# A change to a kernel

A Trainium2 kernel in raw Bass. Each change is traced through the code before it is run; then its result is given, and at the end why.

## The inputs

The reference program's inputs, by name, type and shape:

~~~text
L0_attn_x: float32 [8, 512, 256]
L0_attn_Wq: float32 [256, 256]
L0_attn_Wk: float32 [256, 256]
L0_attn_Wv: float32 [256, 256]
L0_ffn_gate_w: float32 [16, 256]
L0_ffn_w1: float32 [16, 256, 1024]
L0_ffn_w2: float32 [16, 1024, 256]
L1_attn_in_proj_w: float32 [1024, 256]
L1_attn_conv1d_w: float32 [512, 4]
L1_attn_conv1d_b: float32 [512]
L1_attn_x_proj_w: float32 [48, 512]
L1_attn_dt_proj_w: float32 [512, 16]
L1_attn_dt_proj_b: float32 [512]
L1_attn_A_log: float32 [512, 16]
L1_attn_D_param: float32 [512]
L1_attn_out_proj_w: float32 [256, 512]
L1_ffn_weight: float32 [256, 256]
L1_ffn_bias: float32 [256]
~~~

## The kernel

This version passes the check below. Parts that the changes do not touch are left out, as marked.

~~~python
from contextlib import ExitStack
import concourse.bass as bass
from concourse import mybir
F32 = mybir.dt.float32
BF16 = mybir.dt.bfloat16
I32 = mybir.dt.int32
U32 = mybir.dt.uint32
ALU = mybir.AluOpType
ACT = mybir.ActivationFunctionType
AX = mybir.AxisListType
P = 128
BATCH, SEQ, DM = 8, 512, 256
TT = SEQ // P
NT = BATCH * TT
KD = DM // P
# ... lines 16 to 19 left out
EXPERTS, HID = 16, 1024
# ... lines 21 to 25 left out
SLOT_TILES = [(s0, min(P, CAP - s0)) for s0 in range(0, CAP, P)]
EARLY = 12
DI = 512
DC = DI // P
NS = 16
# ... lines 31 to 34 left out
SCALE = HD ** -0.5
QB = 32
NBLK = DM // QB
# ... lines 38 to 41 left out
AHEAD = 4
STACKS = 12
CH = 32
BLOCKS = P // CH
# ... lines 46 to 70 stand in the diff
    nc.gpsimd.indirect_dma_start(io["dispatch"], bass.IndirectOffsetOnAxis(sb["slot"][:, t:t + 1].bitcast(U32), 0),
                                 sb["xn"][:, t, :], None, bounds_check=SLOTS - 1, oob_is_err=False).then_inc(sb["scattered"], 16)
def route_block(nc, io, sb):
    with ExitStack() as ctx:
        def buf(name, shape, dt=F32):
            return ctx.enter_context(nc.sbuf_tensor(name, shape, dt))
        def sem(name):
            return ctx.enter_context(nc.semaphore(name))
        x_in = buf("x_in", [P, NT, DM])
# ... lines 80 to 83 left out
        xn_cur = buf("xn_cur1", [P, 2, TT, DM])
# ... lines 85 to 91 left out
        work = buf("work", [P, NT, EXPERTS])
# ... lines 93 to 126 left out
        rows = zeros.shape[1] // DM * P
        ZERO_FILLS = SLOTS // rows + 1
        HALF = NT // 2
        with nc.Block() as block:
            @block.sync
            def _(sp):
# ... lines 133 to 144 left out
                for r in range(0, SLOTS, rows):
                    sp.dma_start(io["dispatch"][r:r + rows, :].rearrange("(p r) d -> p (r d)", p=P),
                                 zeros[:, :]).then_inc(zero_filled, 16)
                sp.dma_start(io["expert_out"][SLOTS:SLOTS + P, :], zeros[:, 0:DM]).then_inc(zero_filled, 16)
                sp.wait_ge(zero_filled, ZERO_FILLS * 16)
            @block.vector
            def _(dve):
# ... lines 152 to 154 left out
                def statistics(b, par, loads):
# ... lines 156 to 163 left out
                    nc.vector.tensor_scalar(rstd[:, par, :], moments[:, par, :, 1], EPS, None, ALU.add).then_inc(moments_ready, 1)
                def normalise(b, par):
                    dve.wait_ge(rstd_ready, b + 1)
                    dve.wait_ge(xn_kept, b + 1)
                    for t in range(TT):
                        n = nc.vector.tensor_scalar(xn_cur[:, par, t, :], x_in[:, b * TT + t, :], moments[:, par, t, 0:1],
                                                    rstd[:, par, t:t + 1], ALU.subtract, ALU.mult)
                    n.then_inc(xn_ready, 1)
                def choose(h):
# ... lines 173 to 177 left out
                    top_w = top[:, ts].unsqueeze(2).broadcast_to(wide)
                    rev_w = rev[:, :].unsqueeze(1).broadcast_to(wide)
                    nc.vector.tensor_tensor(work[:, ts, :], logits[:, ts, :], top_w, ALU.is_equal)
                    nc.vector.tensor_tensor(place[:, ts, :], logits[:, ts, :], top_w, ALU.subtract).then_inc(top_ready, 1)
                    dve.drain()
                    nc.vector.tensor_tensor(work[:, ts, :], work[:, ts, :], rev_w, ALU.mult)
                    dve.drain()
                    nc.vector.tensor_reduce(rank[:, ts], work[:, ts, :], AX.X, ALU.max)
                    dve.drain()
                    nc.vector.tensor_tensor(onehot[:, ts, :], rev_w, rank[:, ts].unsqueeze(2).broadcast_to(wide),
                                            ALU.is_equal).then_inc(onehot_ready, 1)
                def find_places(h):
                    ts = slice(h * HALF, (h + 1) * HALF)
                    dve.wait_ge(exp_ready, h + 1)
                    nc.vector.tensor_reduce(top[:, ts], total[:, ts, :], AX.X, ALU.add)
# ... lines 193 to 197 left out
                    if h:
                        nc.vector.tensor_tensor(total[:, HALF, :], total[:, HALF, :], carry[:, :], ALU.add)
                        dve.drain()
                    for e in range(EXPERTS):
                        nc.vector.tensor_tensor_scan(place[:, ts, e], total[:, ts, e], zero_nt[:, ts], 0.0, ALU.add, ALU.add)
# ... lines 203 to 208 left out
                    nc.vector.scalar_tensor_tensor(place[:, ts, :].rearrange("p t e -> p (t e)"),
                                                   cum_ps[:, ts, :].rearrange("p t e -> p (t e)"), -1.0,
                                                   place[:, ts, :].rearrange("p t e -> p (t e)"), ALU.add, ALU.add)
                    dve.drain()
                    nc.vector.tensor_tensor(place[:, ts, :], place[:, ts, :], onehot[:, ts, :], ALU.mult)
                    dve.drain()
                    nc.vector.tensor_reduce(slot[:, ts], place[:, ts, :], AX.X, ALU.add)
                    dve.drain()
                    nc.vector.tensor_scalar(keep[:, ts], slot[:, ts], float(CAP), None, ALU.is_lt)
                    nc.vector.scalar_tensor_tensor(slot[:, ts], rank[:, ts], -float(CAP), slot[:, ts], ALU.mult, ALU.add)
                    dve.drain()
                    nc.vector.tensor_tensor(sb["gate"][:, ts], top[:, ts], keep[:, ts], ALU.mult)
                    nc.vector.tensor_tensor(slot[:, ts], slot[:, ts], keep[:, ts], ALU.mult)
                    dve.drain()
                    nc.vector.tensor_scalar(sb["slot"][:, ts], slot[:, ts], float(SLOTS), None, ALU.add).then_inc(slots_ready, 1)
                statistics(0, 0, 16)
                with dve.Fori(0, BATCH // 2 - 1) as i:
                    for j in range(2):
                        statistics(i * 2 + (j + 1), 1 - j, i * 16 + 16 * (1 + j))
# ... lines 228 to 250 left out
            def _(act):
# ... lines 252 to 265 left out
                def exponentials(h):
                    ts = slice(h * HALF, (h + 1) * HALF)
                    act.wait_ge(top_ready, h + 1)
                    nc.scalar.activation(total[:, ts, :], place[:, ts, :], ACT.Exp).then_inc(exp_ready, 1)
# ... lines 270 to 275 left out
            def _(pe):
                pe.wait_ge(const_loaded, 64)
                def turn(b, par):
                    pe.wait_ge(xn_ready, b + 1)
                    for k in range(KD):
                        for t in range(TT):
                            m = nc.tensor.transpose(xt_ps[:, par, k, t * P:(t + 1) * P], xn_cur[:, par, t, k * P:(k + 1) * P],
                                                    sb["ident"][:, :])
                        m.then_inc(xt_done, 1)
# ... lines 285 to 309 left out
def attend_block(nc, io, sb):
    with ExitStack() as ctx:
        def buf(name, shape, dt=F32):
            return ctx.enter_context(nc.sbuf_tensor(name, shape, dt))
# ... lines 314 to 338 left out
        rows = buf("rows", [P, 2, len(SLOT_TILES), DM])
# ... lines 340 to 345 left out
        ps = ctx.enter_context(nc.psum_tensor("ps2", [P, 8, SEQ], F32))
# ... lines 347 to 401 left out
        with nc.Block() as block:
            @block.sync
            def _(sp):
# ... lines 405 to 410 left out
                def load_rows(i, e):
                    for j, (s0, n) in enumerate(SLOT_TILES):
                        sp.dma_start(rows[0:n, i, j, :], io["dispatch"][bass.ds(e * CAP + s0, n), :]).then_inc(w_loaded[i], 16)
# ... lines 414 to 475 left out
            def _(pool):
# ... lines 477 to 487 left out
                def sequence(b, more):
# ... lines 489 to 505 left out
                    nc.gpsimd.tensor_tensor(att[:, :, :], att[:, :, :], x_res[:, :, :], ALU.add).then_inc(x1_ready, 1)
# ... lines 507 to 510 left out
            def _(act):
# ... lines 512 to 517 left out
                def sequence(b, more):
# ... lines 519 to 539 left out
                    for n in range(ALL):
# ... lines 541 to 543 left out
                        nc.scalar.activation(prob[:, n % PB, :, :], ps[:, ST[n % 2]:ST[n % 2] + 2, :], ACT.Exp,
                                             scale=SCALE).then_inc(prob_ready, 1)
# ... lines 546 to 556 left out
            def _(dve):
# ... lines 558 to 581 left out
                def sequence(b, more):
                    def take_expert(i):
                        dve.wait_ge(e_done, b * 3 + i + 1)
                        for j in range(WHOLE):
                            nc.vector.tensor_copy(e_out[:, i, j, :], ps[:, E_OUT[i], j * DM:(j + 1) * DM]).then_inc(e_copied, 1)
                    def take_rest():
                        dve.wait_ge(e_done, b * 3 + 3)
                        nc.vector.tensor_copy(e_rest[:, :], ps[:, E_REST, 0:DM]).then_inc(e_copied, 1)
# ... lines 590 to 626 left out
            def _(pe):
# ... lines 628 to 656 left out
                def sequence(b, more):
                    def turn_rows(i):
                        pe.wait_ge(w_loaded[i], (b + 1) * 16 * (2 + TILES))
                        for k in range(KD):
                            for j, (s0, n) in enumerate(SLOT_TILES):
                                x = nc.tensor.transpose(ps[:, ROWS[i] + k, s0:s0 + n], rows[0:n, i, j, k * P:(k + 1) * P], sb["ident"][0:n, 0:n])
# ... lines 663 to 672 left out
                    def expert_out(i, j, hs):
                        if j == 0 and hs[0] == 0:
                            pe.wait_ge(hid_ready, (2 * b + i + 1) * HC)
                        for h in hs:
                            x = nc.tensor.matmul(ps[:, E_OUT[i], j * DM:(j + 1) * DM], hid[:, h, j * P:(j + 1) * P],
# ... lines 678 to 680 left out
                    def expert_rest(hs):
                        for h in hs:
                            for i in range(2):
                                x = nc.tensor.matmul(ps[i * REST:(i + 1) * REST, E_REST, 0:DM], hid_rest[:, i, h, :], w2[:, i, h, :],
# ... lines 685 to 718 left out
                    def weigh(k):
# ... lines 720 to 763 left out
                    for n in range(ALL):
# ... lines 765 to 769 left out
                        if n >= 4 and n % 2 == 0:
                            weigh((n - 4) // 2)
# ... lines 772 to 783 left out
                    weigh(PVS - 2)
# ... lines 785 to 787 left out
                    weigh(PVS - 1)
# ... lines 789 to 792 left out
def mix_block(nc, io, sb):
    with ExitStack() as ctx:
        def buf(name, shape, dt=F32):
            return ctx.enter_context(nc.sbuf_tensor(name, shape, dt))
# ... lines 797 to 804 left out
        a_neg = buf("a_neg", [P, DC, BLOCKS, QUADS])
        pick = buf("pick", [P, CH])
        d_par = buf("d_par", [P, DC, 1])
        d_diag = buf("d_diag", [P, DC, P])
        out_w = buf("out_w", [P, DC, DM])
        fw_t = buf("fw_t", [P, KD, DM])
# ... lines 811 to 814 left out
        e_rows = buf("e_rows", [P, TT, DM])
        x2 = buf("x2", [P, XS, TT, DM])
        stats = buf("stats3", [P, TT, 6])
        moments = buf("moments3", [P, TT, 2])
# ... lines 819 to 824 stand in the diff
        x_rows = buf("x_rows", [2 * NS + DTR, SEQ])
        inputs = buf("inputs", [P, DC, 2, SEQ])
# ... lines 827 to 843 stand in the diff
        const_loaded = sem("const_loaded3")
        set_up = sem("set_up3")
        a_exp = sem("a_exp")
        a_ready = sem("a_ready")
# ... lines 848 to 863 left out
        in_taken = sem("in_taken")
        u_ready = sem("u_ready")
        z_done = sem("z_done")
# ... lines 867 to 873 left out
        rep_loaded = [sem(f"rep_loaded_{c}") for c in range(RS)]
        dt_done = sem("dt_done")
        dt_taken = sem("dt_taken")
        log_ready = sem("log_ready")
        du_ready = sem("du_ready")
        decay_ready = sem("decay_ready")
        drive_ready = sem("drive_ready")
        state_ready = sem("state_ready")
        read_ready = sem("read_ready")
        summed = sem("summed")
        y_ready = sem("y_ready")
# ... lines 885 to 890 left out
        quant_turned = sem("quant_turned")
        quant_copied = sem("quant_copied")
        out_done = sem("out_done")
        out_copied = sem("out_copied")
        out_stored = sem("out_stored")
        CONSTS = 13
        HALVES = 2
# ... lines 898 to 905 stand in the diff
                def load(b):
                    sp.dma_start(x2[:, b % XS, :, :], io["x1"][b]).then_inc(x1_loaded[b % XS], 16)
                def store_rows(f):
                    sp.wait_ge(rows_copied, f + 1)
                    sp.dma_start(io["bc"][f % 2], x_rows[0:2 * NS, :]).then_inc(bc_stored, 16)
# ... lines 911 to 917 stand in the diff
                def store_inputs(f, c):
                    sp.wait_ge(du_ready, f * DC + c + 1)
                    sp.dma_start(io["rep"][f % 2, c], inputs[:, c, :, :].rearrange("p r t -> p (r t)")).then_inc(rep_stored[c], 16)
                def load_inputs(f, c):
# ... lines 922 to 928 stand in the diff
                        sp.dma_start(rep[:, g % RS, j, :, :].rearrange("p r t -> p (r t)"),
                                     rows.unsqueeze(1).broadcast_to([CH, QUADS, 2 * SEQ])).then_inc(rep_loaded[g % RS], 16)
                load(0)
                in_proj_t = io["in_proj_t"].rearrange("(k p) c -> p k c", p=P)
                for dst, src in ((in_x[:, :, TAPS - 1, :], in_proj_t[:, :, 0:DI]),
                                 (conv_rows, io["conv_w"].unsqueeze(0).broadcast_to([P, TAPS, DI])),
                                 (in_z[:, :, :], in_proj_t[:, :, DI:2 * DI]), (conv_b[:, :, :], io["conv_b"]), (pick[:, :], io["pick"]),
                                 (x_w[:, :, :], io["x_proj_t"]), (dt_w[:, :], io["dt_proj_t"]), (dt_b[:, :, :], io["dt_b"]),
                                 (a_neg[:, :, :, :], io["a_log"]), (d_par[:, :, :], io["d_param"]), (out_w[:, :, :], io["out_proj_t"]),
# ... lines 938 to 943 left out
                for k in range(QUADS):
                    load_quad(0, k)
# ... lines 946 to 949 left out
                for b in range(BATCH + 1):
# ... lines 951 to 955 left out
                    if b:
                        sp.wait_ge(out_copied, b * HALVES)
                        sp.dma_start(io["out"][b - 1].rearrange("(t p) c -> p t c", p=P), x2[:, (b - 1) % XS, :, :]).then_inc(out_stored, 16)
                    if b and b + 2 < BATCH:
                        sp.wait_ge(out_stored, b * 16)
                        load(b + 2)
                    if b + 1 < BATCH:
                        store_inputs(b + 1, 0)
                        load_inputs(b + 1, 0)
                        for c in range(1, DC):
                            store_inputs(b + 1, c)
                            load_quad(b + 1, c - 1)
                        load_quad(b + 1, QUADS - 1)
                sp.wait_ge(out_stored, BATCH * 16)
            @block.gpsimd
            def _(pool):
                def place_gather(f):
                    nc.gpsimd.tensor_copy(slot_cur[:, :], sb["slot"][:, f * TT:(f + 1) * TT])
                    nc.gpsimd.tensor_copy(gate_cur[:, :], sb["gate"][:, f * TT:(f + 1) * TT]).then_inc(slot_ready, 1)
                    pool.drain()
                def gather(f, ts):
                    for t in ts:
                        nc.gpsimd.indirect_dma_start(e_rows[:, t, :], None, io["expert_out"],
                                                     bass.IndirectOffsetOnAxis(slot_cur[:, t:t + 1].bitcast(U32), 0)).then_inc(e_gathered, 16)
                def add_experts(f):
                    pool.wait_ge(e_weighed, f + 1)
                    pool.wait_ge(x1_loaded[f % XS], f // XS * 16 + 16)
                    nc.gpsimd.tensor_tensor(x2[:, f % XS, :, :], x2[:, f % XS, :, :], e_rows[:, :, :], ALU.add).then_inc(x2_ready, 1)
                def root(f):
# ... lines 985 to 987 left out
                    nc.gpsimd.tensor_tensor(rstd[:, :], moments[:, :, 1], eps[:, :], ALU.add)
                    pool.drain()
                    nc.gpsimd.tensor_tensor(rstd[:, :], rstd[:, :], neg_half[:, :], ALU.pow)
                    nc.gpsimd.tensor_scalar(shift[:, :], moments[:, :, 0], -1.0, None, ALU.mult)
                    pool.drain()
                    nc.gpsimd.tensor_tensor(shift[:, :], shift[:, :], rstd[:, :], ALU.mult).then_inc(rstd_ready, 1)
                def scale_down(f):
# ... lines 995 to 997 left out
                    nc.gpsimd.tensor_tensor(blocks(xn[:, :, :]), blocks(xn[:, :, :]), inv_scale[:, :].unsqueeze(2).broadcast_to([P, n, QB]),
                                            ALU.mult).then_inc(scaled, 1)
                def to_grid(f, k):
# ... lines 1001 to 1004 left out
                    if k == 0:
                        nc.gpsimd.tensor_tensor(xn[:, :, :], xn[:, :, :], nudge, ALU.add).then_inc(nudged, 1)
                    else:
                        nc.gpsimd.tensor_tensor(xn[:, :, :], xn[:, :, :], xn_step[:, :, :], (ALU.add, ALU.subtract)[k - 1])
                def scale_up(f):
                    pool.drain()
                    n = TT * NBLK
                    nc.gpsimd.tensor_tensor(blocks(xn[:, :, :]), blocks(xn[:, :, :]), absmax[:, :, 0].unsqueeze(2).broadcast_to([P, n, QB]),
                                            ALU.mult).then_inc(quant_ready, 1)
                def scale_input(f, c):
                    if c == 0:
                        pool.wait_ge(log_ready, f + 1)
                    nc.gpsimd.tensor_tensor(delta[:, c, :], delta[:, c, :], du[:, c, :], ALU.add)
                    pool.drain()
                    nc.gpsimd.tensor_tensor(du[:, c, :], delta[:, c, :], u[:, (f * DC + c) % US, :], ALU.mult)
                    pool.drain()
                    nc.gpsimd.memset(delta[:, c, 0:1], RESET).then_inc(du_ready, 1)
                def drive(b, q):
                    c, k, h, n = q // PER_CHUNK, q % PER_CHUNK // 2, q % 2, b * PIECES + q
                    g = b * DC + c
                    if q % PER_CHUNK == 0:
                        pool.wait_ge(rep_loaded[g % RS], (g // RS + 1) * BLOCKS * 16)
                    if c == 0 and h == 0:
                        pool.wait_ge(bc_loaded[k], b * 16 + 16)
                    if n >= WS:
                        pool.wait_ge(summed, (n - WS) // 2 + 1)
                    nc.gpsimd.tensor_tensor(work[:, n % WS, :, :], rep[:, g % RS, 2 * h:2 * h + 2, 1, :],
                                            bc[:, k, 0, :].unsqueeze(1).broadcast_to([P, 2, SEQ]), ALU.mult).then_inc(drive_ready, 1)
# ... lines 1033 to 1036 left out
                gather(0, range(TT))
                add_experts(0)
                root(0)
# ... lines 1040 to 1045 left out
                gather(1, range(TT))
# ... lines 1047 to 1050 left out
                for n in range(BATCH * PIECES):
                    drive(n // PIECES, n % PIECES)
                    if n == FIRST_POOL["add"]:
                        add_experts(1)
                    if n == FIRST_POOL["root"]:
                        root(1)
                    for f, at in chains(n):
                        if f > 1:
                            if at == POOL_AT["gather"]:
                                pool.drain()
                                place_gather(f)
                                gather(f, range(2))
                            if at == POOL_AT["gather"] + 1:
                                gather(f, range(2, TT))
                            if at == POOL_AT["add"]:
                                add_experts(f)
                            if at == POOL_AT["root"]:
                                root(f)
                        if at == POOL_AT["down"]:
                            scale_down(f)
                        for k in range(GRID_STEPS):
                            if at == POOL_AT["grid"] + k:
                                to_grid(f, k)
                        if at == POOL_AT["up"]:
                            scale_up(f)
                        for c in range(DC):
                            if at == POOL_AT["input"] + c:
# ... lines 1078 to 1080 left out
            def _(act):
                def weigh_experts(f):
                    act.wait_ge(e_gathered, (f + 1) * TT * 16)
                    for t in range(TT):
                        r = nc.scalar.activation(e_rows[:, t, :], e_rows[:, t, :], ACT.Copy, scale=gate_cur[:, t:t + 1])
                    r.then_inc(e_weighed, 1)
                def normalise(f):
                    act.wait_ge(rstd_ready, f + 1)
                    if f:
                        act.wait_ge(quant_turned, f * KD)
                    for t in range(TT):
                        r = nc.scalar.activation(xn[:, t, :], x2[:, f % XS, t, :], ACT.Identity, scale=rstd[:, t:t + 1], bias=shift[:, t:t + 1])
# ... lines 1093 to 1096 left out
                def take_x(f, c, bank):
                    act.wait_ge(in_done, f * DC + c + 1)
                    nc.scalar.activation(u[:, (f * DC + c) % US, :], ps[:, bank, :], ACT.Identity, bias=conv_b[:, c, :]).then_inc(in_taken, 1)
                def silu_u(f):
                    act.drain()
                    for c in range(0, DC, 2):
                        s = (f * DC + c) % US
                        r = nc.scalar.activation(u[:, s:s + 2, :], u[:, s:s + 2, :], ACT.Silu)
                    r.then_inc(u_ready, 1)
                def scale_step(f):
# ... lines 1107 to 1109 left out
                    nc.scalar.activation(nudge, xn_step[:, :, :], ACT.Copy, scale=-2.0 ** -22)
                    nc.scalar.activation(xn_step[:, :, :], xn_step[:, :, :], ACT.Copy, scale=1.5 * 2.0 ** 20).then_inc(step_scaled, 1)
                def copy_rows(f, bank):
                    act.wait_ge(xp_done, f + 1)
                    if f:
                        act.wait_ge(bc_stored, f * 16)
                    nc.scalar.activation(x_rows[:, :], ps[0:2 * NS + DTR, bank, :], ACT.Copy).then_inc(rows_copied, 1)
                def take_dt(f, c, bank):
                    act.wait_ge(dt_done, f * DC + c + 1)
                    if f:
                        act.wait_ge(rep_stored[c], f * 16)
                    if c == DC - 1:
                        act.wait_ge(nudged, f + 1)
                    nc.scalar.activation(delta[:, c, :], ps[:, bank, :], ACT.Relu, bias=dt_b[:, c, :])
                    nc.scalar.activation(du[:, c, :], ps[:, bank, :], ACT.Abs, bias=dt_b[:, c, :]).then_inc(dt_taken, 1)
                def exponents(f):
                    act.drain()
                    nc.scalar.activation(du, du, ACT.Exp, scale=-1.0)
                def softplus(f):
                    act.drain()
                    nc.scalar.activation(du, du, ACT.Ln, bias=1.0).then_inc(log_ready, 1)
                def take_z(f, c, bank):
                    act.wait_ge(z_done, f * DC + c + 1)
                    nc.scalar.activation(sz[:, f % 2, c, :], ps[:, bank, :], ACT.Copy).then_inc(z_taken, 1)
                def silu_z(f):
                    act.drain()
                    nc.scalar.activation(sz[:, f % 2, :, :], sz[:, f % 2, :, :], ACT.Silu).then_inc(sz_ready, 1)
                def copy_quant(f, k, bank):
                    act.wait_ge(quant_turned, f * KD + k + 1)
                    nc.scalar.activation(quant_t[:, f % 2, k, :], ps[:, bank, :], ACT.Copy).then_inc(quant_copied, 1)
                def copy_out(b, h, bank):
                    act.wait_ge(out_done, b * HALVES + h + 1)
                    nc.scalar.activation(x2[:, b % XS, 2 * h:2 * h + 2, :], ps[:, bank, :].rearrange("p (t d) -> p t d", d=DM),
                                         ACT.Copy).then_inc(out_copied, 1)
                def decay(b, q):
                    c, k, h, n = q // PER_CHUNK, q % PER_CHUNK // 2, q % 2, b * PIECES + q
# ... lines 1146 to 1157 stand in the diff
                for c in range(DC):
                    e = nc.scalar.activation(d_diag[:, c, :], sb["ident"][:, :], ACT.Copy, scale=d_par[:, c, :])
                e.then_inc(diag_ready, 1)
                normalise(0)
# ... lines 1162 to 1167 left out
                for c in range(DC):
                    act.wait_ge(z_done, c + 1)
                    nc.scalar.activation(sz[:, 0, c, :], ps[:, Z_FIRST[c], :], ACT.Silu).then_inc(z_taken, 1)
                copy_rows(0, 2)
                scale_step(0)
                for c in range(DC):
                    take_dt(0, c, DT_FIRST[c])
                exponents(0)
                softplus(0)
                act.wait_ge(a_ready, 1)
                for n in range(BATCH * PIECES):
                    b, q = n // PIECES, n % PIECES
                    decay(b, q)
                    if n == FIRST_ACT["w"]:
                        act.wait_ge(w_turned, 1)
                        nc.scalar.activation(fw_t[:, :, :], ps[:, TB[0], :].rearrange("p (k d) -> p k d", d=DM), ACT.Copy).then_inc(w_copied, 1)
                    for k in range(KD):
                        if n == FIRST_ACT["quant"][k]:
                            copy_quant(0, k, TB[1 - k])
                    if n == FIRST_ACT["weigh"]:
# ... lines 1188 to 1194 stand in the diff
                        if at == ACT_AT["normalise"]:
                            normalise(f)
                        for k in range(KD):
                            if at == ACT_AT["turned"][k]:
                                copy_turned(f, k, TB[k])
                        for c in range(DC):
                            if at == ACT_AT["x"][c]:
                                take_x(f, c, TB[c % 2])
                        if at == ACT_AT["silu_u"]:
                            silu_u(f)
# ... lines 1205 to 1226 stand in the diff
            def _(dve):
                def statistics(f):
                    dve.wait_ge(x2_ready, f + 1)
                    for t in range(TT):
# ... lines 1231 to 1243 left out
                def block_scale(f):
                    dve.drain()
                    nc.vector.tensor_scalar(absmax[:, :, 0], absmax[:, :, 0], 1.0 / GRID_MAX, 1e-30, ALU.mult, ALU.max)
                    dve.drain()
                    nc.vector.reciprocal(inv_scale[:, :], absmax[:, :, 0]).then_inc(scale_ready, 1)
                def binade(f):
                    dve.wait_ge(scaled, f + 1)
                    nc.vector.tensor_scalar(xn_step[:, :, :].bitcast(I32), xn[:, :, :].bitcast(I32), 0x7F800000, None, ALU.bitwise_and)
                    dve.drain()
                    cross = xn_step[:, :, :].rearrange("p t c -> p (t c)").rearrange("p (c i) -> p i c", i=2)
                    nc.vector.tensor_scalar(cross, cross, 1.0, 4.0, ALU.max, ALU.min).then_inc(step_ready, 1)
                def tap_weights():
                    dve.wait_ge(const_loaded, CONSTS * 16)
                    raw = in_x[:, :, TAPS - 1, :]
                    for tap in range(TAPS):
                        if tap == TAPS - 1:
# ... lines 1260 to 1285 stand in the diff
                    n = KD * NBLK
                    amax, rec = absmax[:, 0:n, 0], inv_scale[:, 0:n]
                    halves = flat.rearrange("p (h c) -> p h c", h=2)
                    dve.wait_ge(quant_ready, 1)
                    nc.vector.tensor_reduce(amax, blk, AX.X, ALU.max, apply_absolute_value=True)
                    dve.drain()
                    nc.vector.tensor_scalar(amax, amax, 1.0 / GRID_MAX, 1e-30, ALU.mult, ALU.max)
# ... lines 1293 to 1295 left out
                    nc.vector.tensor_tensor(blk, blk, rec.unsqueeze(2).broadcast_to([P, n, QB]), ALU.mult)
# ... lines 1297 to 1300 left out
                    for factor in (-2.0 ** -22, 1.5 * 2.0 ** 20, -1.5 * 2.0 ** 20):
                        dve.drain()
                        nc.vector.scalar_tensor_tensor(halves, fw_step, factor, halves, ALU.mult, ALU.add)
                    dve.drain()
                    nc.vector.tensor_tensor(blk, blk, amax.unsqueeze(2).broadcast_to([P, n, QB]), ALU.mult).then_inc(w_quant, 1)
                tap_weights()
                dve.wait_ge(a_exp, 1)
                nc.vector.tensor_scalar(a_neg[:, :, :, :], a_neg[:, :, :, :], -1.0, -1e-30, ALU.mult, ALU.min).then_inc(a_ready, 1)
                statistics(0)
                aggregate(0)
                block_max(0)
                block_scale(0)
# ... lines 1313 to 1319 stand in the diff
                    if n == FIRST_DVE["statistics"]:
                        statistics(1)
                    if n == FIRST_DVE["statistics"] + 1:
                        aggregate(1)
                    for f, at in chains(n):
                        if f > 1 and at == DVE_AT["statistics"]:
                            statistics(f)
                        if f > 1 and at == DVE_AT["statistics"] + 1:
                            aggregate(f)
                        if at == DVE_AT["max"]:
                            block_max(f)
                        if at == DVE_AT["max"] + 1:
                            block_scale(f)
# ... lines 1333 to 1340 stand in the diff
                def turn(k, bank, done):
                    for t in range(TT):
                        x = nc.tensor.transpose(ps[:, bank, t * P:(t + 1) * P], xn[:, t, k * P:(k + 1) * P], sb["ident"][:, :])
                    x.then_inc(done, 1)
                def in_proj(bank, c, done):
                    for k in range(KD):
                        x = nc.tensor.matmul(ps[:, bank, :], in_z[:, k, c * P:(c + 1) * P], xn_t[:, k, :], start=(k == 0), stop=(k == KD - 1))
                    x.then_inc(done, 1)
# ... lines 1349 to 1355 left out
                def project_bc(f, bank):
                    pe.wait_ge(u_ready, f + 1)
                    for c in range(DC):
                        x = nc.tensor.matmul(ps[0:2 * NS + DTR, bank, :], x_w[:, c, :], u[:, (f * DC + c) % US, :], start=(c == 0), stop=(c == DC - 1))
                    x.then_inc(xp_done, 1)
# ... lines 1361 to 1375 stand in the diff
                    o = ps[:, bank, (t % 2) * DM:(t % 2) * DM + DM]
                    for c in range(DC):
                        nc.tensor.matmul(o, sz[:, b % 2, c, t * P:(t + 1) * P], out_w[:, c, :], start=(c == 0), stop=False)
                    for k in range(KD):
                        nc.tensor.matmul(o, quant_t[:, b % 2, k, t * P:(t + 1) * P], fw_t[:, k, :], start=False, stop=False)
                    nc.tensor.matmul(o, one_row, bias, start=False, stop=False)
                    x = nc.tensor.matmul(o, sb["ident"][:, :], x2[:, b % XS, t, :], start=False, stop=True)
                    if t % 2:
                        x.then_inc(out_done, 1)
                def turn_weights():
                    pe.wait_ge(w_quant, 1)
                    for k in range(KD):
                        for t in range(KD):
                            x = nc.tensor.transpose(ps[:, TB[0], k * DM + t * P:k * DM + (t + 1) * P], fw_raw[:, t, k * P:(k + 1) * P],
# ... lines 1390 to 1392 left out
                for k in range(KD):
                    turn(k, k, xt_done)
# ... lines 1395 to 1399 left out
                for c in range(DC):
                    in_proj(Z_FIRST[c], c, z_done)
                project_bc(0, 2)
                pe.wait_ge(rows_copied, 1)
                for c in range(DC):
# ... lines 1405 to 1417 stand in the diff
                            pe.wait_ge(quant_ready, 1)
                            if k:
                                pe.wait_ge(w_copied, 1)
                            turn(k, TB[1 - k], quant_turned)
                    for t in range(TT):
                        if b and q == OUT_PROJ[t]:
                            if t == 0:
                                pe.wait_ge(y_ready, b * DC)
                                pe.wait_ge(w_copied, 1)
                                pe.wait_ge(quant_copied, b * KD)
                                if b + 1 < BATCH:
# ... lines 1429 to 1437 stand in the diff
                                pe.wait_ge(xn_ready, f + 1)
                                pe.wait_ge(quant_copied, f * KD)
                                turn(k, TB[k], xt_done)
                        for c in range(DC):
                            if at == PE_AT["x"][c]:
                                if c == 0:
                                    pe.wait_ge(xt_copied, f * KD + KD)
                                elif c > 1:
                                    pe.wait_ge(in_taken, (f - 1) * DC + c - 1)
                                in_proj_taps(TB[c % 2], c, range(TAPS // 2), in_done)
# ... lines 1448 to 1454 stand in the diff
                                    pe.wait_ge(rows_copied, f + 1)
                                elif c == 1 and f > 1:
# ... lines 1457 to 1475 stand in the diff
                pe.wait_ge(y_ready, BATCH * DC)
                for t in range(TT):
                    if t == 0:
                        pe.wait_ge(out_copied, (BATCH - 1) * HALVES)
                    out_proj(BATCH - 1, t, TB[t // 2])
_INS = ["x", "attn_w", "cos", "sin", "gate_t", "w1", "w2", "in_proj_t", "conv_w", "conv_b", "x_proj_t", "dt_proj_t",
        "dt_b", "a_log", "d_param", "out_proj_t", "fw", "fbias", "ident", "pick", "tri", "rev"]
def layer_kernel(nc, io):
    io["dispatch"] = nc.dram_tensor("dispatch", (SLOTS, DM), F32, kind="Internal").ap()
    io["expert_out"] = nc.dram_tensor("expert_out", (SLOTS + P, DM), F32, kind="Internal").ap()
    io["parts"] = nc.dram_tensor("qk_parts", (3, 4, HD, P // HD, SEQ), BF16, kind="Internal").ap()
    io["maxima"] = nc.dram_tensor("maxima", (MROWS * GH, SEQ), BF16, kind="Internal").ap()
    io["bc"] = nc.dram_tensor("bc_rows", (2, 2 * NS, SEQ), F32, kind="Internal").ap()
    io["rep"] = nc.dram_tensor("rep_rows", (2, DC, P, 2 * SEQ), F32, kind="Internal").ap()
    io["x1"] = nc.dram_tensor("x1", (BATCH, P, TT, DM), F32, kind="Internal").ap()
    with ExitStack() as ctx:
# ... lines 1492 to 1498 left out
        with nc.sbuf_tensor("xn_sb", [P, NT, DM], F32) as xn:
# ... lines 1500 to 1503 left out
def layout(inputs):
# ... lines 1505 to 1515 left out
    spread = lambda a: a.reshape(DC, BLOCKS, CH, QUADS, NS // QUADS).transpose(2, 4, 0, 1, 3).reshape(P, DC, BLOCKS, QUADS)
    return {
# ... lines 1518 to 1524 left out
        "out_proj_t": chan(i["L1_attn_out_proj_w"].T), "fw": i["L1_ffn_weight"], "fbias": i["L1_ffn_bias"].reshape(1, DM),
        "ident": np.eye(P, dtype=np.float32), "pick": np.repeat(np.eye(CH, dtype=np.float32), QUADS, axis=0), "tri": np.triu(np.ones((P, P), np.float32)),
        "rev": np.tile(EXPERTS - np.arange(EXPERTS, dtype=np.float32), (P, 1)),
    }
def kernel(**inputs):
# ... lines 1530 to 1534 left out
    io = {k: nc.dram_tensor(f"in_{k}", arrays[f"in_{k}"].shape, mybir.dt.from_np(arrays[f"in_{k}"].dtype),
                            kind="ExternalInput").ap() for k in _INS}
    io["out"] = nc.dram_tensor("out_0", (BATCH, SEQ, DM), F32, kind="ExternalOutput").ap()
# ... lines 1538 to 1540 left out
~~~

## The check

Each version is built for the chip and then run in the instruction-level simulator with its race detector on. The run must end, and the outputs must be finite and agree with the reference within bounds. A version can fail by a data race, a semaphore race, a deadlock, NaN or inf, wrong values, a read of memory that it has not written, or a refusal by the build. The simulator fills memory that was never written with NaN and refuses most reads of bytes that still belong to an earlier tile. The race detector takes semaphore waits and drains, with what follows from them, as order. Queue order serves between TensorE's matmuls and transposes, except in the row-tile case below; on another engine it does not order a compute instruction's write after an earlier compute instruction's read, whatever the distance. It also counts as data races, when nothing orders them, two engines on one PSUM bank and 32-partition quadrant, reads included; two matmuls from different row tiles of one tiling mode into one bank and quadrant; and two Pool instructions in which different Q7 cores both read or both write the same 16 partitions, the cores being counted from each operand's start partition. A wait on an engine's compute instruction covers its earlier compute instructions. Most reads of SBUF or PSUM bytes last written under another tensor's name are refused, padding included.

## Change 1, to the kernel above

~~~diff
--- before.py
+++ after.py
@@ -46,25 +46,25 @@
 QUADS = NS // BLOCKS
 PIECES = DC * QUADS * BLOCKS // 2
 PER_CHUNK = PIECES // DC
-WS = 7
-DS = 5
+WS = 8
+PLACES = 5
 XS = 3
-US = 6
+US = 8
 RS = 2
 RESET = 1e35
 GRID_STEPS = 3
 LATE = 5
 Z_FIRST = (6, 7, 0, 1)
 DT_FIRST = (3, 4, 5, 2)
-GATE = 3
-PE_AT = {"turn_x": (-2, -1), "x": (1, 3, 5, 7), "bc": 11, "dt": (14, 15, 16, 17), "z": (18, 19, 20, 21), "turn_quant": (22, 23)}
-ACT_AT = {"normalise": 0, "turned": (3, 4), "x": (7, 9, 11, 13), "silu_u": 13, "step": 12, "rows": 16, "dt": (19, 20, 21, 22), "softplus": 23,
-          "z": (24, 25, 26, 27), "silu_z": 27, "quant": (28, 29), "weigh": -8}
-DVE_AT = {"max": 0, "binade": 5, "statistics": -8}
-POOL_AT = {"down": 7, "grid": 14, "up": 17, "gather": -11, "add": -5, "input": 25, "root": -1}
-OUT_PROJ, OUT_COPY = (9, 10, 12, 13), (15, 18)
-FIRST_PE = {"w": 1, "turn_quant": (2, 3)}
-FIRST_ACT = {"w": 4, "quant": (5, 6), "weigh": 0}
+GATE = 2
+PE_AT = {"turn_x": (-1, -1), "x": (1, 3, 5, 7), "bc": 13, "dt": (15, 15, 17, 17), "z": (19, 19, 23, 23), "turn_quant": (25, 25)}
+ACT_AT = {"normalise": -2, "turned": (1, 1), "x": (4, 6, 8, 10), "silu_u": 11, "step": 7, "rows": 15, "dt": (17, 17, 19, 19), "softplus": 21,
+          "weigh": -10, "z": (23, 23, 25, 25), "silu_z": 26, "quant": (28, 28)}
+DVE_AT = {"max": 0, "binade": 4, "statistics": -7}
+POOL_AT = {"down": 6, "grid": 11, "up": 14, "gather": -15, "add": -5, "input": 26, "root": -1}
+OUT_PROJ, OUT_COPY = (9, 10, 11, 12), (12, 14)
+FIRST_PE = {"w": 0, "turn_quant": (1, 2)}
+FIRST_ACT = {"w": 1, "quant": (2, 3), "weigh": 0}
 FIRST_DVE = {"statistics": 2}
 FIRST_POOL = {"add": 2, "root": 4}
 def scatter(nc, io, sb, t):
@@ -819,6 +819,7 @@
         rstd = buf("rstd3", [P, TT])
         shift = buf("shift", [P, TT])
         xn = buf("xn3", [P, TT, DM])
+        xn_step = buf("xn_step", [P, TT, DM])
         xn_t = buf("xn_t3", [P, KD, SEQ])
         u = buf("u", [P, US, SEQ])
         sz = buf("sz", [P, 2, DC, SEQ])
@@ -827,17 +828,15 @@
         rep = buf("rep", [P, RS, BLOCKS, 2, SEQ])
         bc = buf("bc", [P, QUADS, 2, SEQ])
         work = buf("work3", [P, WS, 2, SEQ])
-        decays = buf("decays", [P, DS, 2, SEQ])
         absmax = buf("absmax", [P, TT * NBLK, 2])
         inv_scale = buf("inv_scale", [P, TT * NBLK])
         quant_t = buf("quant_t", [P, 2, KD, SEQ])
         ps = ctx.enter_context(nc.psum_tensor("ps3", [P, 8, SEQ], F32))
-        YB, TB = (6, 7), (4, 5)
+        YB, TB = 5, (6, 7)
         dt_w, dt_low = rows_w[2 * NS:, :], x_rows[2 * NS:, :]
         bias, one_row = rows_w[0:1, 0:DM], rows_w[0:1, DM:DM + P]
         fw_raw = sz[:, 1, 0, :].rearrange("p (t c) -> p t c", c=DM)
         fw_step = sz[:, 1, 1, :].rearrange("p (h c) -> p h c", h=2)
-        xn_step = e_rows
         conv_rows = work[:, 0:2, :, :].rearrange("p a i t -> p (a i) t")
         nudge = inputs[:, DC - 1, :, :].rearrange("p r (t d) -> p (r t) d", d=DM)
         delta, du = inputs[:, :, 0, :], inputs[:, :, 1, :]
@@ -898,8 +897,8 @@
         blocks = lambda t: t.rearrange("p t (n c) -> p (t n) c", c=QB)
         def chains(n):
             return [(f, n - (f - 1) * PIECES - (LATE if f == 1 else 0)) for f in range(1, BATCH)]
-        def state(n):
-            return ps[:, 2 * (n % 2):2 * (n % 2) + 2, :]
+        def state(m):
+            return ps[:, m % PLACES, :]
         with nc.Block() as block:
             @block.sync
             def _(sp):
@@ -911,7 +910,7 @@
                     sp.wait_ge(bc_stored, f * 16 + 16)
                 def load_quad(f, k):
                     if f:
-                        sp.wait_ge(read_ready, f * PIECES - PER_CHUNK + 2 * k + 2)
+                        sp.wait_ge(read_ready, 2 * (f * PIECES - PER_CHUNK + 2 * k + 2))
                     rows = io["bc"][f % 2].rearrange("(n r) t -> n (r t)", r=2)[QUADS * k:QUADS * k + QUADS, :]
                     sp.dma_start(bc[:, k, :, :].rearrange("p r t -> p (r t)"),
                                  rows.unsqueeze(0).broadcast_to([CH, QUADS, 2 * SEQ])).then_inc(bc_loaded[k], 16)
@@ -922,7 +921,7 @@
                     g = f * DC + c
                     sp.wait_ge(rep_stored[c], f * 16 + 16)
                     if g >= RS:
-                        sp.wait_ge(decay_ready, (g - RS + 1) * PER_CHUNK)
+                        sp.wait_ge(decay_ready, 2 * (g - RS + 1) * PER_CHUNK)
                         sp.wait_ge(drive_ready, (g - RS + 1) * PER_CHUNK)
                     for j in range(BLOCKS):
                         rows = io["rep"][f % 2, c, j * CH:(j + 1) * CH, :]
@@ -1146,12 +1145,12 @@
                     g = b * DC + c
                     if q % PER_CHUNK == 0:
                         act.wait_ge(rep_loaded[g % RS], (g // RS + 1) * BLOCKS * 16)
-                    if n >= DS:
-                        act.wait_ge(state_ready, n - DS + 1)
                     for i in range(2):
-                        e = nc.scalar.activation(decays[:, n % DS, i, :], rep[:, g % RS, 2 * h + i, 0, :], ACT.Exp,
-                                                 scale=a_neg[:, c, 2 * h + i, k:k + 1])
-                    e.then_inc(decay_ready, 1)
+                        m = 2 * n + i
+                        if m >= PLACES:
+                            act.wait_ge(read_ready, m - PLACES + 1)
+                        nc.scalar.activation(state(m), rep[:, g % RS, 2 * h + i, 0, :], ACT.Exp,
+                                             scale=a_neg[:, c, 2 * h + i, k:k + 1]).then_inc(decay_ready, 1)
                 weigh_experts(0)
                 act.wait_ge(const_loaded, CONSTS * 16)
                 nc.scalar.activation(a_neg[:, :, :, :], a_neg[:, :, :, :], ACT.Exp).then_inc(a_exp, 1)
@@ -1188,7 +1187,7 @@
                         weigh_experts(1)
                     for h in range(HALVES):
                         if b and q == OUT_COPY[h]:
-                            copy_out(b - 1, h, TB[0])
+                            copy_out(b - 1, h, TB[h])
                     for f, at in chains(n):
                         if f > 1 and at == ACT_AT["weigh"]:
                             weigh_experts(f)
@@ -1205,22 +1204,22 @@
                         if at == ACT_AT["step"]:
                             scale_step(f)
                         if at == ACT_AT["rows"]:
-                            copy_rows(f, TB[1])
+                            copy_rows(f, TB[0])
                         for c in range(DC):
                             if at == ACT_AT["dt"][c]:
-                                take_dt(f, c, TB[1 - c % 2])
+                                take_dt(f, c, TB[c % 2])
                         if at == ACT_AT["softplus"] - 1:
                             exponents(f)
                         if at == ACT_AT["softplus"]:
                             softplus(f)
                         for c in range(DC):
                             if at == ACT_AT["z"][c]:
-                                take_z(f, c, TB[1 - c % 2])
+                                take_z(f, c, TB[c % 2])
                         if at == ACT_AT["silu_z"]:
                             silu_z(f)
                         for k in range(KD):
                             if at == ACT_AT["quant"][k]:
-                                copy_quant(f, k, TB[1 - k])
+                                copy_quant(f, k, TB[k])
                 for h in range(HALVES):
                     copy_out(BATCH - 1, h, TB[h])
             @block.vector
@@ -1260,26 +1259,24 @@
                             dve.drain()
                         r = nc.vector.tensor_tensor(in_x[:, :, tap, :], raw, conv_rows[:, tap, :].unsqueeze(1).broadcast_to([P, KD, DI]), ALU.mult)
                     r.then_inc(taps_ready, 1)
-                def scan(b, q):
-                    n = b * PIECES + q
-                    dve.wait_ge(decay_ready, n + 1)
-                    dve.wait_ge(drive_ready, n + 1)
-                    if n > 1:
-                        dve.wait_ge(read_ready, n - 1)
-                    s = state(n).rearrange("p i t -> p (i t)")
-                    nc.vector.tensor_tensor_scan(s, decays[:, n % DS, :, :].rearrange("p i t -> p (i t)"),
-                                                 work[:, n % WS, :, :].rearrange("p i t -> p (i t)"), 0.0, ALU.mult, ALU.add).then_inc(state_ready, 1)
-                def read(n):
+                def scan(m):
+                    n, i = m // 2, m % 2
+                    dve.wait_ge(decay_ready, m + 1)
+                    if i == 0:
+                        dve.wait_ge(drive_ready, n + 1)
+                    nc.vector.tensor_tensor_scan(state(m), state(m), work[:, n % WS, i, :], 0.0, ALU.mult, ALU.add).then_inc(state_ready, 1)
+                def read(m):
+                    n, i = m // 2, m % 2
                     k = n % PER_CHUNK // 2
-                    dve.wait_ge(state_ready, n + 1)
-                    nc.vector.tensor_tensor(work[:, n % WS, :, :], state(n), bc[:, k, 1, :].unsqueeze(1).broadcast_to([P, 2, SEQ]), ALU.mult).then_inc(read_ready, 1)
+                    dve.wait_ge(state_ready, m + 1)
+                    nc.vector.tensor_tensor(work[:, n % WS, i, :], state(m), bc[:, k, 1, :], ALU.mult).then_inc(read_ready, 1)
                 def gate_y(b, c):
                     dve.wait_ge(summed, (b * PIECES + (c + 1) * PER_CHUNK) // 2)
                     if b:
                         dve.wait_ge(sz_ready, b)
                     else:
                         dve.wait_ge(z_taken, DC)
-                    nc.vector.tensor_tensor(sz[:, b % 2, c, :], ps[:, YB[c % 2], :], sz[:, b % 2, c, :], ALU.mult).then_inc(y_ready, 1)
+                    nc.vector.tensor_tensor(sz[:, b % 2, c, :], ps[:, YB, :], sz[:, b % 2, c, :], ALU.mult).then_inc(y_ready, 1)
                 def quantise_weights():
                     flat = fw_raw.rearrange("p t c -> p (t c)")
                     blk = blocks(fw_raw)
@@ -1313,7 +1310,7 @@
                 binade(0)
                 quantise_weights()
                 for n in range(BATCH * PIECES):
-                    scan(n // PIECES, n % PIECES)
+                    scan(2 * n)
                     if n > PER_CHUNK and (n - GATE) % PER_CHUNK == 0:
                         c = (n - GATE) // PER_CHUNK - 1
                         gate_y(c // DC, c % DC)
@@ -1333,8 +1330,10 @@
                         if at == DVE_AT["binade"]:
                             binade(f)
                     if n:
-                        read(n - 1)
-                read(BATCH * PIECES - 1)
+                        read(2 * n - 1)
+                    scan(2 * n + 1)
+                    read(2 * n)
+                read(2 * BATCH * PIECES - 1)
                 gate_y(BATCH - 1, DC - 1)
             @block.tensor
             def _(pe):
@@ -1361,15 +1360,15 @@
                 def project_dt(f, c, bank):
                     nc.tensor.matmul(ps[:, bank, :], dt_w[:, c * P:(c + 1) * P], dt_low[:, :], start=True, stop=True).then_inc(dt_done, 1)
                 def seed(b, c):
-                    if b * DC + c >= 2:
-                        pe.wait_ge(y_ready, b * DC + c - 1)
-                    nc.tensor.matmul(ps[:, YB[c % 2], :], d_diag[:, c, :], u[:, (b * DC + c) % US, :], start=True, stop=False)
+                    if c or b:
+                        pe.wait_ge(y_ready, b * DC + c)
+                    nc.tensor.matmul(ps[:, YB, :], d_diag[:, c, :], u[:, (b * DC + c) % US, :], start=True, stop=False)
                 def sum_states(k):
-                    pe.wait_ge(read_ready, 2 * k + 2)
+                    pe.wait_ge(read_ready, 4 * k + 4)
                     for n in (2 * k, 2 * k + 1):
                         for i in range(2):
                             j = 2 * (n % 2) + i
-                            x = nc.tensor.matmul(ps[j * CH:(j + 1) * CH, YB[n // PER_CHUNK % 2], :], pick[:, :], work[:, n % WS, i, :],
+                            x = nc.tensor.matmul(ps[j * CH:(j + 1) * CH, YB, :], pick[:, :], work[:, n % WS, i, :],
                                                  start=False, stop=(n % PER_CHUNK >= PER_CHUNK - 2))
                     x.then_inc(summed, 1)
                 def out_proj(b, t, bank):
@@ -1405,13 +1404,11 @@
                     project_dt(0, c, DT_FIRST[c])
                 pe.wait_ge(diag_ready, 1)
                 pe.wait_ge(z_taken, DC)
+                pe.wait_ge(dt_taken, DC)
                 pe.wait_ge(set_up, 1)
                 for n in range(BATCH * PIECES):
                     b, q = n // PIECES, n % PIECES
-                    if q % PER_CHUNK == 0:
-                        seed(b, q // PER_CHUNK)
                     if n == FIRST_PE["w"]:
-                        pe.wait_ge(dt_taken, DC)
                         turn_weights()
                     for k in range(KD):
                         if n == FIRST_PE["turn_quant"][k]:
@@ -1429,9 +1426,9 @@
                                     pe.wait_ge(in_taken, b * DC + DC - 1)
                                 else:
                                     pe.wait_ge(quant_copied, BATCH * KD)
-                            if t == 2:
-                                pe.wait_ge(out_copied, (b - 1) * HALVES + 1)
-                            out_proj(b - 1, t, TB[0])
+                            if t == 2 and b + 1 < BATCH:
+                                pe.wait_ge(in_taken, b * DC + DC)
+                            out_proj(b - 1, t, TB[t // 2])
                     for f, at in chains(n):
                         for k in range(KD):
                             if at == PE_AT["turn_x"][k]:
@@ -1448,7 +1445,9 @@
                             if at == PE_AT["x"][c] + 1:
                                 in_proj_taps(TB[c % 2], c, range(TAPS // 2, TAPS), in_done)
                         if at == PE_AT["bc"]:
-                            project_bc(f, TB[1])
+                            if f > 1:
+                                pe.wait_ge(out_copied, (f - 2) * HALVES + 1)
+                            project_bc(f, TB[0])
                         for c in range(DC):
                             if at == PE_AT["dt"][c]:
                                 if c == 0:
@@ -1457,19 +1456,21 @@
                                     pe.wait_ge(out_copied, (f - 1) * HALVES)
                                 elif c > 1:
                                     pe.wait_ge(dt_taken, f * DC + c - 1)
-                                project_dt(f, c, TB[1 - c % 2])
+                                project_dt(f, c, TB[c % 2])
                         for c in range(DC):
                             if at == PE_AT["z"][c]:
                                 if c < 2:
                                     pe.wait_ge(dt_taken, f * DC + DC - 1 + c)
                                 else:
                                     pe.wait_ge(z_taken, f * DC + c - 1)
-                                in_proj(TB[1 - c % 2], c, z_done)
+                                in_proj(TB[c % 2], c, z_done)
                         for k in range(KD):
                             if at == PE_AT["turn_quant"][k]:
                                 pe.wait_ge(quant_ready, f + 1)
                                 pe.wait_ge(z_taken, f * DC + DC - 1 + k)
-                                turn(k, TB[1 - k], quant_turned)
+                                turn(k, TB[k], quant_turned)
+                    if q % PER_CHUNK == 2:
+                        seed(b, q // PER_CHUNK)
                     if n and n % 2 == 0:
                         sum_states(n // 2 - 1)
                 sum_states(BATCH * PIECES // 2 - 1)
~~~

### Trace

1. The hunks, in order.
 - Constants: WS 7→8, DS replaced by PLACES=5, US 6→8, GATE 3→2, all the position tables moved. LATE stays 5.
 - Buffers: new `xn_step` buffer, `decays` gone, YB=5, TB=(6,7), `xn_step = e_rows` gone.
 - `state(m)` is one bank of 0–4.
 - `load_quad` and `load_inputs` waits are doubled for read_ready and decay_ready.
 - `decay` writes PSUM and increments once per half.
 - `copy_out`, `copy_rows`, `take_dt`, `take_z`, `copy_quant` change banks.
 - `scan` and `read` work per half m; `gate_y` uses bank 5.
 - DVE loop order is scan(2n), gate_y and chain work, read(2n-1), scan(2n+1), read(2n).
 - `seed` and `sum_states` use one bank; PE waits on dt_taken before the loop; `seed` moves to q%8==2, after the chains.
 - out_proj, bc, dt, z and turn_quant change banks and some waits.

2. Sizes. DC=512/128=4, BLOCKS=4, QUADS=16/4=4, so PIECES=32 and PER_CHUNK=8. SBUF per partition: `decays` frees 5·2·512·4 = 20 KiB; `work` adds 4 KiB, `u` 4 KiB, `xn_step` 4 KiB. The total shrinks by 8 KiB, so space is no concern. `conv_rows = work[:, 0:2, ...]` still fits.

3. State ring. Can ACT overwrite a bank still in use? `act.wait_ge(read_ready, m - PLACES + 1)`: for m=5 it waits for read_ready 1, which is read(0) of bank 0. For m=67 it waits for 63, which is read(62), and 67%5 = 62%5 = 2. Scan waits decay_ready m+1 and read waits state_ready m+1, so each bank passes ACT → DVE → DVE → ACT with waits.

4. First trip. Banks 0–4 held z and dt results, read by ACT. A write after an earlier read on ACT needs more than queue order; `exponents(0)` and `softplus(0)` each begin with `act.drain()` after those reads, before decay(0,0).

5. Operand legality. The scan has PSUM in0, SBUF in1 and an fp32 PSUM output; the read has one PSUM input and an SBUF output. The Trainium skill (PSUM page) allows VectorE at most one tensor input from PSUM and 4-byte writes there. Both are met.

6. Bank 5. DT_FIRST uses it; the added `pe.wait_ge(dt_taken, DC)` covers ACT's read before seed(0,0) at n=2. At n=8, sum_states(3) brings summed to 4. DVE at n=10 runs gate_y(0,0), waiting for 4. PE at n=10 runs seed(0,1) with y_ready 1, then sum_states(4). Last: the tail sum_states(127) waits read_ready 512, met by the tail read(511); gate_y(7,3) then waits summed 128. This rotation is consistent.

7. Work ring. drive(8) waits summed (0)//2+1=1, given by PE at n=2. drive(9) waits 1 as well, and pieces 0 and 1 are both in that sum. Slots are eight apart, so the count agrees.

8. u ring with US=8. take_x(f,c) reuses the slot of f-2. PE's seed(f-2,c) precedes the matmul whose in_done ACT waits for. Pool's use is covered through rep_stored, waited by take_dt(f-1,c), because that store follows du_ready.

9. TB banks around out_proj. For b+1<BATCH, t=0 waits in_taken b·4+3, so TB[0] is past x chunk 2; t=2 waits in_taken b·4+4, so TB[1] is past chunk 3. bc of the next chain waits out_copied (f-2)·2+1 before it reuses TB[0].

10. Chain 1 is shifted by LATE: `n - (f - 1) * PIECES - (LATE if f == 1 else 0)`, so at = n-5. PE turn_quant (25) falls at n=30 and chain 2 turn_x (-1) at n=31, waiting for quant_copied 4, which ACT gives at at=28, n=33. Can ACT reach n=33? The halves of decay n=33 need read_ready 62 and 63, available from DVE n=31. ACT also needs rep_loaded for g=4 at n=32, which comes from load_inputs(1,0). That needs du_ready 5, so the Pool positions are the next question.

11. Pool `input` moved from 25 to 26. With f=1, scale_input(1,0) is selected at n-5=26, so n=31, and scale_input(1,1) at n=32. Before, they were at n=30 and n=31. In the Pool loop `drive(n // PIECES, n % PIECES)` comes first in each trip, then the chain work. So at n=32 drive(1,0) precedes scale_input(1,1).

12. What does drive(1,0) wait for? q=0 gives c=0, k=0, h=0. It takes `pool.wait_ge(rep_loaded[g % RS], ...)` with g=4, and `pool.wait_ge(bc_loaded[k], b * 16 + 16)`, that is bc_loaded[0] ≥ 32. load_quad(0,0) gave 16; the second 16 must come from load_quad(1,0).

13. Where is load_quad(1,0) issued? In SP's trip b=0:
 `store_inputs(b + 1, 0)`, `load_inputs(b + 1, 0)`, then for c=1 `store_inputs(b + 1, c)` and only then `load_quad(b + 1, c - 1)`. store_inputs(1,1) begins with `sp.wait_ge(du_ready, f * DC + c + 1)` = 6. SP's waits are taken in order on its queue, so load_quad(1,0) is not issued before du_ready is 6.

14. Who brings du_ready to 6? The increment printed is in scale_input's `memset(...).then_inc(du_ready, 1)`. f=0 gives 4, scale_input(1,0) at n=31 gives 5, and scale_input(1,1) would give 6. It stands after drive(1,0) on the Pool queue. Pool waits for bc_loaded[0], SP waits for du_ready 6, and Pool gives 6 only after its own wait.

15. Could an unprinted line break the cycle? Lines 951–955 precede these SP lines. A further load of quad 0 there would upset the b·16+16 count; a further du_ready increment would upset the f·4+c+1 count. The body under `if at == POOL_AT["input"] + c:` is left out, but it is untouched, and in the earlier version it met the same count with input=25: scale_input(1,1) at n=31, one trip before drive(32). That slack was exactly one trip, and moving to 26 uses it up. Later batches have no LATE: scale_input(f,1) is at q=27, well before the next drive with q=0.

16. Is the Pool certain to get there? At n=31, drive(31) waits summed (23)//2+1=12, given by PE at n=24. scale_input(1,0) waits log_ready 2 from softplus at at=21, n=26 on ACT. No printed line points to an earlier stop.

17. Weighing. PSUM rotation, operand rules and space all close. The wait cycle between Pool and SP at piece 32 does not depend on timing: every schedule reaches it, and DVE, ACT and PE then starve. The forecast is a hang in the first trip of batch 1.

Verdict before the run: it deadlocks (chance of passing: 6 in 100).

### Result

The version deadlocked.

~~~text
DeadlockException: Deadlock detected!
simulate(): machine quiescent with 53 timeline(s) still parked — deadlock:
  core 0 I-3901: parked on SemWait { wait: SyncWait { sync_type: semaphore, id: 203, ant_name: Some("du_ready"), wait_mode: sem_ge_imm, wait_value: Some(6), wait_reg: None }, receive_overhead_ns: 0 }
  core 0 I-4449: parked on SemWait { wait: SyncWait { sync_type: semaphore, id: 190, ant_name: Some("bc_loaded_0"), wait_mode: sem_ge_imm, wait_value: Some(32), wait_reg: None }, receive_overhead_ns: 8 }
  core 0 I-5607: parked on SemWait { wait: SyncWait { sync_type: semaphore, id: 207, ant_name: Some("read_ready"), wait_mode: sem_ge_imm, wait_value: Some(64), wait_reg: None }, receive_overhead_ns: 8 }
[cut]
~~~

## Trying a fix

Steps 11 to 16 found it: `du_ready` 6 is SP's wait in `store_inputs(1, 1)`, `bc_loaded_0` 32 is Pool's in `drive(1, 0)`. `read_ready` 64 fits `sum_states(15)` or decay half 68, both downstream; the message is cut. `scale_input(1, 1)` must precede piece 32.

~~~diff
--- before.py
+++ after.py
@@ -62,5 +62,5 @@
           "weigh": -10, "z": (23, 23, 25, 25), "silu_z": 26, "quant": (28, 28)}
 DVE_AT = {"max": 0, "binade": 4, "statistics": -7}
-POOL_AT = {"down": 6, "grid": 11, "up": 14, "gather": -15, "add": -5, "input": 26, "root": -1}
+POOL_AT = {"down": 6, "grid": 11, "up": 14, "gather": -15, "add": -5, "input": 25, "root": -1}
 OUT_PROJ, OUT_COPY = (9, 10, 11, 12), (12, 14)
 FIRST_PE = {"w": 0, "turn_quant": (1, 2)}
~~~

With 25, `scale_input(1, 1)` falls at n=31, so `du_ready` reaches 6 before `drive(1, 0)` and SP can issue `load_quad(1, 0)`. Softplus, at 21, still comes first, and no count or buffer changes. The third and fourth increments, at n=32 and 33, precede the quads that n=36 and 38 need. The remaining risk is a race or a stall in batch 1 or later, which the first hang kept from running; the waits recounted there close. Chance of passing: 85 in 100.

The patched version passed the check.

The pass confirms that moving `scale_input(1, 1)` to n=31 breaks the cycle (the patched version was not run on a chip). It cures the fault and gives up one value of the change, `"input": 26`. "must precede piece 32" holds only for the printed SP order: issuing `load_quad(b + 1, c - 1)` before `store_inputs(b + 1, c)` is another place to mend, unproven here. The try's list of quads leaves out quad 1: the third increment, at n=32, frees the load of quad 1, which n=34 needs, and the fourth, at n=33, frees quad 2 for n=36 and after it quad 3 for n=38.

## Why change 1 failed

The deciding rule comes from the code: each engine meets its waits in program order, and each needed the other's later instruction. Before the change, the input position 25 put the increment one trip ahead of the drive that depends on it. A chip would hang too (not run); the Trainium skill's page on debugging hangs names unsatisfiable semaphore waits as a cause.

The trace in hindsight. The trace's forecast was right. Steps 11 to 14 decided it, and the message names both waits they derived. Step 1 is wrong that all the position tables moved: `FIRST_DVE` and `FIRST_POOL` are unchanged in the diff, which does not touch the cycle. Step 15 rested on the left-out body under `if at == POOL_AT["input"] + c:`, taken as unchanged; step 16 rested on no earlier stop being printed. The parked waits and the pass of the patched version, which moves that one position alone, bear both out. The first result did not settle all the bank and ring checks of steps 3 to 9, because the run stopped at the start of batch 1; the patched version, which leaves those lines as they were, passes the simulator's check.

To carry over. When a software-pipelined stage moves, recount on both queues the first trip where its increment is needed, including any start offset such as `LATE`, and where the other queue waits for that increment before it issues a load, check that the stage's own engine makes the increment before it waits for that load.
